# A change to a kernel

A Trainium2 kernel in raw Bass. Each change is traced through the code before it is run; then its result is given, and at the end why.

## The inputs

From the reference program:

~~~python
kernel_name = 'mk_gnn_resnorm_d4_gnn_r64_679e37'
~~~

The reference program's inputs, by name, type and shape:

~~~text
x: float32 [20000, 256]
src: int32 [5000]
dst: int32 [5000]
edge_attr_64: float32 [5000, 64]
L0_gnn_Wq: float32 [256, 256]
L0_gnn_bq: float32 [256]
L0_gnn_Wk: float32 [256, 256]
L0_gnn_bk: float32 [256]
L0_gnn_Wv: float32 [256, 256]
L0_gnn_bv: float32 [256]
L0_gnn_Wskip: float32 [256, 256]
L0_gnn_bskip: float32 [256]
L0_gnn_gamma: float32 [256]
L0_gnn_beta_ln: float32 [256]
L1_gnn_W: float32 [256, 256]
L1_gnn_W_e: float32 [64, 256]
L1_gnn_att_src: float32 [8, 32]
L1_gnn_att_dst: float32 [8, 32]
L1_gnn_att_edge: float32 [8, 32]
L1_gnn_bias: float32 [256]
L1_gnn_gamma: float32 [256]
L1_gnn_beta: float32 [256]
L2_gnn_W_in: float32 [256, 256]
L2_gnn_b_in: float32 [256]
L2_gnn_W_agg: float32 [3, 256, 256]
L2_gnn_W_self: float32 [3, 256, 256]
L2_gnn_b_hid: float32 [3, 256]
L2_gnn_W_out: float32 [256, 256]
L2_gnn_b_out: float32 [256]
L3_gnn_W1: float32 [256, 512]
L3_gnn_b1: float32 [512]
L3_gnn_W2: float32 [512, 512]
L3_gnn_b2: float32 [512]
L3_gnn_W3: float32 [512, 256]
L3_gnn_b3: float32 [256]
~~~

## The kernel

This version passes the check below. Parts that the changes do not touch are left out, as marked.

~~~python
from contextlib import ExitStack
import concourse.bass as bass
from concourse import mybir
F32 = mybir.dt.float32
I32 = mybir.dt.int32
U32 = mybir.dt.uint32
BF16 = mybir.dt.bfloat16
ALU = mybir.AluOpType
ACT = mybir.ActivationFunctionType
AX = mybir.AxisListType
P = 128
R = 125
J = 4
C = R * J
D = 256
DB = D // P
EPS = 1e-5
BIG = 1e30
def rows_of(table, n):
    return table[bass.ds(n * C, C), :].rearrange("(j p) d -> p j d", p=R)
def wide(row, j=J):
    return row.unsqueeze(1).broadcast_to([row.shape[0], j, row.shape[1]])
def wait(e, s, value):
    e.wait_ge(s, value)
    e.nop(nofuse=True)
def transposes(e, K, out, rows, blocks, width=P):
    for k in range(blocks):
        for j in range(J):
            last = e.transpose(out[0:width, k, j * R:(j + 1) * R],
                               rows[:, j, k * width:(k + 1) * width], K["ident"][0:R, 0:R])
    return last
def product_T(e, out, w, m, xT, blocks, first=True, last=True):
    for k in range(blocks):
        mm = e.matmul(out, w[:, k, m * P:(m + 1) * P], xT[:, k, :],
                      start=first and k == 0, stop=last and k == blocks - 1)
    return mm
def product_rows(e, out, w, xT, blocks, aggT=None, ident=None):
    for j in range(J):
        if aggT is None:
            for k in range(blocks):
                mm = e.matmul(out[0:R, j, :], xT[:, k, j * R:(j + 1) * R], w[:, k, :],
                              start=k == 0, stop=k == blocks - 1)
        else:
            for m in range(DB):
                half = out[0:R, j, m * P:(m + 1) * P]
                for k in range(blocks):
                    e.matmul(half, xT[:, k, j * R:(j + 1) * R], w[:, k, m * P:(m + 1) * P],
                             start=k == 0, stop=False)
                mm = e.matmul(half, aggT[:, m, j * R:(j + 1) * R], ident[:, :], start=False, stop=True)
    return mm
def agg_rows(e, out, aggT, ident):
    for j in range(J):
# ... lines 53 to 59 stand in the diff
    wait(e, L["s_stats"], t)
# ... lines 61 to 71 stand in the diff
    e.wait_ge(L["s_vare"], t)
    e.tensor_tensor(L["rstd"][:, :], L["vare"][:, :], K["mhalf"][:, :], ALU.pow).then_inc(L["s_rstd"], 1)
def ln_buffers(sb, sem, name):
    return dict(
        stats=sb(f"{name}_stats", [R, J, 6]), mv=sb(f"{name}_mv", [R, J, 2]),
        vare=sb(f"{name}_vare", [R, J]), rstd=sb(f"{name}_rstd", [R, J]),
        s_stats=sem(f"{name}_s_stats"), s_var=sem(f"{name}_s_var"),
        s_vare=sem(f"{name}_s_vare"), s_rstd=sem(f"{name}_s_rstd"))
def scopes(nc, ctx, name):
    def sb(n, s, d=F32):
        return ctx.enter_context(nc.sbuf_tensor(f"{name}_{n}", s, d))
    def ps(n, s, d=F32):
        return ctx.enter_context(nc.psum_tensor(f"{name}_{n}", s, d))
    sems = []
    def sem(n):
        sems.append(nc.alloc_semaphore(name=f"{name}_{n}"))
        return sems[-1]
    def done():
        if sems:
            nc.clear_and_free_semaphores(sems)
            nc.all_engine_barrier()
    ctx.callback(done)
    return sb, ps, sem
def load_constants(nc, K, A):
    mats = {"Wq": A["L0_gnn_Wq"], "Wk": A["L0_gnn_Wk"], "Wv": A["L0_gnn_Wv"], "Wskip": A["L0_gnn_Wskip"],
            "W": A["L1_gnn_W"], "W_in": A["L2_gnn_W_in"], "W_out": A["L2_gnn_W_out"],
            "W1": A["L3_gnn_W1"], "W2": A["L3_gnn_W2"], "W3": A["L3_gnn_W3"]}
    for l in range(3):
        mats[f"Wagg{l}"] = A["L2_gnn_W_agg"][l]
        mats[f"Wself{l}"] = A["L2_gnn_W_self"][l]
    cols = {"bq": A["L0_gnn_bq"], "bk": A["L0_gnn_bk"], "bv": A["L0_gnn_bv"], "b_in": A["L2_gnn_b_in"],
            "b1": A["L3_gnn_b1"], "b2": A["L3_gnn_b2"]}
    for l in range(3):
        cols[f"b_hid{l}"] = A["L2_gnn_b_hid"][l]
    rows = {"bskip": A["L0_gnn_bskip"], "gamma0": A["L0_gnn_gamma"], "beta0": A["L0_gnn_beta_ln"],
            "bias1": A["L1_gnn_bias"], "gamma1": A["L1_gnn_gamma"], "beta1": A["L1_gnn_beta"],
            "b_out": A["L2_gnn_b_out"], "b3": A["L3_gnn_b3"]}
    sb = K["sb"]
    for n, m in mats.items():
        K[n] = sb(n, [P, m.shape[0] // P, m.shape[1]])
    for n, m in cols.items():
        K[n] = sb(n, [P, m.shape[0] // P])
    for n, m in rows.items():
        K[n] = sb(n, [R, m.shape[0]])
    K["ident"] = sb("ident", [P, P])
    K["mhalf"] = sb("mhalf", [R, J])
    with ExitStack() as ctx:
        sem = scopes(nc, ctx, "const")[2]
        s_w, s_i0, s_i1 = sem("s_w"), sem("s_i0"), sem("s_i1")
        block = ctx.enter_context(nc.Block())
        @block.sync
        def _(e):
            for n, m in mats.items():
                e.dma_start(K[n][:, :, :], m.rearrange("(k p) n -> p k n", p=P)).then_inc(s_w, 16)
            for n, m in cols.items():
                e.dma_start(K[n][:, :], m.rearrange("(k p) -> p k", p=P),
                            allow_slow_non_contiguous=True).then_inc(s_w, 16)
            for n, m in rows.items():
                e.dma_start(K[n][:, :], m.unsqueeze(0).broadcast_to([R, m.shape[0]])).then_inc(s_w, 16)
            e.wait_ge(s_w, 16 * (len(mats) + len(cols) + len(rows)))
        @block.gpsimd
        def _(e):
            e.memset(K["mhalf"][:, :], -0.5)
            e.memset(K["ident"][:, :], 0.0).then_inc(s_i0, 1)
            e.wait_ge(s_i0, 1)
            e.affine_select(out=K["ident"][:, :], in_=K["ident"][:, :], compare_op=ALU.not_equal, fill=1.0,
                            base=0, pattern=[[-1, P]], channel_multiplier=1).then_inc(s_i1, 1)
def dense(nc, K, A, N):
    chunks = N // C
    RING = 2
    with ExitStack() as ctx:
        sb, ps, sem = scopes(nc, ctx, "dense")
        xr, xb, u = sb("xr", [R, J, D]), sb("xb", [R, J, D]), sb("u", [R, J, D])
        v = sb("v", [R, J, D])
        x1, x2, x3 = sb("x1", [R, J, D]), sb("x2", [R, J, D]), sb("x3", [R, J, D])
        t3, o, z = sb("t3", [R, J, D]), sb("o", [R, J, D]), sb("z", [R, J, D])
        xT, x2T, x3T = sb("xT", [P, DB, C]), sb("x2T", [P, DB, C]), sb("x3T", [P, DB, C])
        h = [sb(f"h{i}", [P, DB, C]) for i in range(2)]
        g1, g2 = sb("g1", [P, 2 * DB, C]), sb("g2", [P, 2 * DB, C])
        pF = ps("pF", [P, DB, 512])
        pG = ps("pG", [P, J, D])
        pO = ps("pO", [P, J, D])
# ... lines 154 to 163 stand in the diff
                                                sem("s_x3T"), sem("s_x3Tc"))
        s_z, s_za, s_zr, s_zb, s_out, s_st = (sem("s_z"), sem("s_za"), sem("s_zr"), sem("s_zb"),
                                              sem("s_out"), sem("s_st"))
        s_out0 = sem("s_out0")
        groups = [(K["W_in"], x2T, DB, m, K["b_in"], h[0], False) for m in range(DB)]
        for l in range(3):
            groups += [(K[f"Wself{l}"], h[l % 2], DB, m, K[f"b_hid{l}"], h[(l + 1) % 2], True)
                       for m in range(DB)]
        hL = h[1]
        G2 = len(groups)
        groups += [(K["W1"], x3T, DB, m, K["b1"], g1, True) for m in range(2 * DB)]
        groups += [(K["W2"], g1, 2 * DB, m, K["b2"], g2, True) for m in range(2 * DB)]
        G = len(groups)
        block = ctx.enter_context(nc.Block())
        @block.sync
        def _(e):
            e.dma_start(xr[:], rows_of(A["x"], 0)).then_inc(s_x, 16)
            with e.Fori(0, chunks - 1) as c:
                wait(e, s_t0, c + 1)
                e.dma_start(xr[:], rows_of(A["x"], c + 1)).then_inc(s_x, 16)
                wait(e, s_out, c + 1)
                e.dma_start(rows_of(A["out"], c), o[:]).then_inc(s_st, 16)
            e.wait_ge(s_out, chunks)
            e.dma_start(rows_of(A["out"], chunks - 1), o[:]).then_inc(s_st, 16)
            e.wait_ge(s_st, 16 * chunks + 1)
        def pe_front_x(e, c):
            wait(e, s_x, 16 * c + 16)
            transposes(e, K, pF, xr, DB).then_inc(s_xT, 1)
        def pe_front_skip(e, c):
            wait(e, s_xTc, c + 1)
            product_rows(e, pG, K["Wskip"], xT, DB).then_inc(s_skip, 1)
        def pe_front_x2(e, c):
            wait(e, s_x2, c + 1)
            transposes(e, K, pF, x2, DB).then_inc(s_x2T, 1)
        def pe_group(e, c, g):
            w, xin, nb, m, _, _, _ = groups[g]
            first_of_layer = g == 0 or groups[g - 1][1] is not xin
            wait(e, s_ev, c * G + (RING + g if first_of_layer else g + 1))
            product_T(e, ring[:, g % RING, 0:C], w, m, xin, nb).then_inc(s_mm, 1)
        def pe_back_1(e, c):
            wait(e, s_x2Tc, c + 1)
            for g in range(G2):
                pe_group(e, c, g)
            wait(e, s_ev, c * G + G2 + RING)
            product_rows(e, pO, K["W_out"], hL, DB).then_inc(s_o, 1)
        def pe_back_2(e, c):
            wait(e, s_x3, c + 1)
            transposes(e, K, pF, x3, DB).then_inc(s_x3T, 1)
            wait(e, s_x3Tc, c + 1)
            for g in range(G2, G):
                pe_group(e, c, g)
            wait(e, s_ev, c * G + G + RING)
            product_rows(e, pO, K["W3"], g2, 2 * DB).then_inc(s_z, 1)
        @block.tensor
        def _(e):
            pe_front_x(e, 0)
# ... lines 220 to 228 stand in the diff
            pe_back_2(e, chunks - 1)
        def act_evac(e, c, g):
            _, _, _, m, bias, out, relu = groups[g]
            e.wait_ge(s_mm, c * G + g + 1)
            e.activation(out[:, m, :], ring[:, g % RING, 0:C], ACT.Relu if relu else ACT.Identity,
                         bias=bias[:, m:m + 1]).then_inc(s_ev, 1)
        def act_front_x(e, c):
            e.wait_ge(s_xT, c + 1)
            e.activation(xT[:, :, :], pF[:, :, 0:C], ACT.Copy).then_inc(s_xTc, 1)
        def act_gelu(e, c):
            e.wait_ge(s_u, c + 1)
            e.activation(v[:, :, :], u[:, :, :], ACT.Gelu).then_inc(s_g, 1)
        def act_front_x2(e, c):
            e.wait_ge(s_x2T, c + 1)
            e.activation(x2T[:, :, :], pF[:, :, 0:C], ACT.Copy).then_inc(s_x2Tc, 1)
        @block.scalar
        def _(e):
            e.sem_inc(s_ev, RING)
            act_front_x(e, 0)
            act_gelu(e, 0)
            act_front_x2(e, 0)
            def act_back_1(c):
                for g in range(G2):
                    act_evac(e, c, g)
            def act_back_2(c):
                e.wait_ge(s_x3T, c + 1)
                e.activation(x3T[:, :, :], pF[:, :, 0:C], ACT.Copy).then_inc(s_x3Tc, 1)
                for g in range(G2, G):
                    act_evac(e, c, g)
            def act_final(c):
# ... lines 259 to 267 stand in the diff
            act_back_1(chunks - 1)
            act_back_2(chunks - 1)
            act_final(chunks - 1)
        def dve_front_u(e, c):
# ... lines 272 to 287 stand in the diff
            e.tensor_tensor(t3[:, :, :], pO[0:R, :, :], wide(K["b_out"][:, :]), ALU.add).then_inc(s_oa, 1)
            e.wait_ge(s_oa, c + 1)
            e.tensor_tensor(t3[:, :, :], t3[:, :, :], x2[:, :, :], ALU.add).then_inc(s_ob, 1)
            e.wait_ge(s_ob, c + 1)
            ln_vector(e, K, LB, 2 * c + 1, t3, x3).then_inc(s_x3, 1)
        def dve_back_2(e, c):
            e.drain()
            e.wait_ge(s_z, c + 1)
            e.tensor_tensor(z[:, :, :], pO[0:R, :, :], wide(K["b3"][:, :]), ALU.add).then_inc(s_za, 1)
            e.wait_ge(s_zr, c + 1)
            e.tensor_tensor(t3[:, :, :], z[:, :, :], x3[:, :, :], ALU.add).then_inc(s_zb, 1)
            e.wait_ge(s_zb, c + 1)
            ln_vector(e, K, LB, 2 * c + 2, t3, z).then_inc(s_out0, 1)
# ... lines 301 to 346 stand in the diff
            ln_pool(e, K, LB, 2 * (chunks - 1) + 2)
            pool_out(chunks - 1)
TILES = 40
U = 8
FAR = 1 << 17
def column_loop(e, K, body):
    with e.Fori(0, TILES // U) as i:
        body(i)
def rank_edges(nc, K, A, name, key, table):
    E = key.shape[0]
    with ExitStack() as ctx:
        sb, ps, sem = scopes(nc, ctx, name)
        keyI, keyF = sb("keyI", [R, E], I32), sb("keyF", [R, E])
        count, before = sb("count", [R, 2 * E]), sb("before", [R, 2 * E], BF16)
        less = sb("less", [R, E], BF16)
        srcC, dstC, keyC = sb("srcC", [R, TILES], I32), sb("dstC", [R, TILES], I32), sb("keyC", [R, TILES])
        rank, rankU = sb("rank", [R, TILES]), sb("rankU", [R, TILES], U32)
        pay = sb("pay", [R, TILES, 4], I32)
        idx8, pay8 = sb("idx8", [R, U], U32), sb("pay8", [R, U, 4], I32)
        s_ld, s_count, s_pos, s_rank, s_c8, s_sc = (sem("s_ld"), sem("s_count"), sem("s_pos"),
                                                    sem("s_rank"), sem("s_c8"), sem("s_sc"))
        block = ctx.enter_context(nc.Block())
        @block.sync
        def _(e):
            e.dma_start(keyI[:], key.unsqueeze(0).broadcast_to([R, E])).then_inc(s_ld, 16)
            for c, a in ((srcC, A["src"]), (dstC, A["dst"])):
                e.dma_start(c[:], a.rearrange("(t p) -> p t", p=R), allow_slow_non_contiguous=True)\
                    .then_inc(s_ld, 16)
        @block.vector
        def _(e):
            e.wait_ge(s_ld, 48)
            e.tensor_copy(keyF[:], keyI[:])
            e.tensor_copy(keyC[:], (srcC if key is A["src"] else dstC)[:])
            e.wait_ge(s_pos, 1)
            e.tensor_copy(pay[:, :, 0], srcC[:])
            e.tensor_copy(pay[:, :, 1], dstC[:])
            e.wait_ge(s_count, 1)
            e.tensor_scalar(before[:], count[:], float(E), 0.5, ALU.is_lt, ALU.mult)
            e.drain()
            with e.Fori(0, TILES) as t:
                e.scalar_tensor_tensor(out=less[:], in0=keyF[:], scalar=keyC[:, bass.ds(t, 1)],
                                       in1=before[:, bass.ds(t * (-R) + E, E)], op0=ALU.subtract,
                                       op1=ALU.is_lt, accum_out=rank[:, bass.ds(t, 1)])
                e.drain()
            e.tensor_copy(rankU[:], rank[:]).then_inc(s_rank, 1)
        @block.gpsimd
        def _(e):
            e.memset(pay[:], 0)
            e.drain()
            e.iota(pay[:, :, 2], pattern=[[R, TILES]], base=0, channel_multiplier=1).then_inc(s_pos, 1)
            e.iota(count[:], pattern=[[1, 2 * E]], base=0, channel_multiplier=-1,
                   allow_small_or_imprecise_dtypes=True).then_inc(s_count, 1)
            e.wait_ge(s_rank, 1)
            def body(i):
                e.tensor_copy(idx8[:], rankU[:, bass.ds(i * U, U)])
                e.tensor_copy(pay8[:], pay[:, bass.ds(i * U, U), :]).then_inc(s_c8, 1)
                wait(e, s_c8, i + 1)
                for k in range(U):
                    e.indirect_dma_start(table, bass.IndirectOffsetOnAxis(ap=idx8[:, k:k + 1], axis=0),
                                         pay8[:, k, :], None).then_inc(s_sc, 16)
                wait(e, s_sc, i * (16 * U) + 16 * U)
            column_loop(e, K, body)
def load_sorted(nc, K, A, S):
    with ExitStack() as ctx:
        sb, ps, sem = scopes(nc, ctx, "sorted")
        rows = [sb(f"rows{i}", [R, TILES, 4], I32) for i in range(2)]
        keyT = [sb(f"keyT{i}", [TILES, R]) for i in range(2)]
        pk = ps("pk", [P, 2, 512])
        zero = sb("zero", [R, 4 * K["N"] // R])
        s_ld, s_col, s_T, s_Tc, s_st, s_z, s_ord = (sem("s_ld"), sem("s_col"), sem("s_T"), sem("s_Tc"),
                                                    sem("s_st"), sem("s_z"), sem("s_ord"))
        block = ctx.enter_context(nc.Block())
        @block.sync
        def _(e):
            for i in range(2):
                e.dma_start(rows[i][:], S["edges"][i].rearrange("(t p) w -> p t w", p=R)).then_inc(s_ld, 16)
            e.wait_ge(s_z, 1)
            e.dma_start(S["nodes"].rearrange("(p a) w -> p (a w)", p=R), zero[:]).then_inc(s_st, 16)
            e.wait_ge(s_Tc, 1)
            for i in range(2):
# ... lines 427 to 451 left out
        sb, ps, sem = scopes(nc, ctx, name)
# ... lines 453 to 465 left out
def node_maps(nc, K, A, S):
    E, N = K["E"], K["N"]
    with ExitStack() as ctx:
        sb, ps, sem = scopes(nc, ctx, "maps")
# ... lines 470 to 493 left out
        def _(e):
# ... lines 495 to 497 left out
            for i in range(2):
                if i:
                    e.wait_ge(s_c, 1)
                e.tensor_tensor_scan(cnt[:], seg[i][:, 0:E], one[:, 0:1].broadcast_to([P, E]), 0.0,
                                     ALU.mult, ALU.add).then_inc(s_cnt, 1)
            e.wait_ge(s_c, 2)
            e.wait_ge(s_pos, 1)
            for i in range(2):
# ... lines 506 to 509 left out
                e.tensor_scalar(atF[:], (K["dstF"][0] if i == 0 else K["srcF"][1])[:], 2.0, float(i),
                                ALU.mult, ALU.add)
                e.drain()
                e.scalar_tensor_tensor(out=atF[:], in0=same[i][:], scalar=float(FAR), in1=atF[:],
                                       op0=ALU.mult, op1=ALU.add)
# ... lines 515 to 519 left out
            def map1(n, out):
                a, b = info[n][:, :, 0], info[n][:, :, 2]
                e.tensor_tensor(tmp[0][:], a, b, ALU.subtract)
                e.tensor_scalar(tmp[1][:], a, 0.0, None, ALU.is_gt)
                e.drain()
                e.scalar_tensor_tensor(out=tmp[2][:], in0=tmp[0][:], scalar=-float(E), in1=tmp[1][:],
                                       op0=ALU.add, op1=ALU.mult)
# ... lines 527 to 532 left out
            def map2(n, out):
                a, b = info[n][:, :, 0], info[n][:, :, 2]
                e.tensor_tensor(tmp[0][:], b, a, ALU.subtract)
                e.tensor_scalar(tmp[1][:], b, 0.0, None, ALU.is_gt)
                e.drain()
                e.scalar_tensor_tensor(out=tmp[2][:], in0=tmp[0][:], scalar=float(E), in1=tmp[1][:],
                                       op0=ALU.add, op1=ALU.mult)
# ... lines 540 to 551 left out
            e.scalar_tensor_tensor(out=tmp[0][:], in0=same[0][:], scalar=float(FAR), in1=K["dstF"][0][:],
                                   op0=ALU.mult, op1=ALU.add)
# ... lines 554 to 558 left out
            e.scalar_tensor_tensor(out=tmp[3][:], in0=tmp[2][:], scalar=float(FAR), in1=K["srcF"][1][:],
                                   op0=ALU.mult, op1=ALU.add)
# ... lines 561 to 566 left out
            e.tensor_tensor(K["norm3"][:], tmp[2][:], tmp[3][:], ALU.mult)
            e.tensor_tensor(K["self3"][:], tmp[3][:], tmp[3][:], ALU.mult)
# ... lines 569 to 614 left out
def att_weights(nc, K, A):
    with ExitStack() as ctx:
        sb, ps, sem = scopes(nc, ctx, "att")
        We = sb("We", [64, D])
        att = {n: sb(n, [P, D]) for n in ("src", "dst", "edge")}
# ... lines 620 to 622 left out
        drams = {"src": A["L1_gnn_att_src"], "dst": A["L1_gnn_att_dst"], "edge": A["L1_gnn_att_edge"]}
# ... lines 624 to 630 left out
        def _(e):
            e.wait_ge(s_ld, 64)
            for n, out in (("src", K["WAs"]), ("dst", K["WAd"])):
                e.drain()
                e.tensor_tensor(prod[:], K["W"][:, :, :], att[n][:].unsqueeze(1).broadcast_to([P, DB, D]), ALU.mult)
# ... lines 636 to 638 left out
            e.tensor_tensor(prod[0:64, 0, :], We[:], att["edge"][0:64, :], ALU.mult)
# ... lines 640 to 660 left out
def edge_scan(e, seg, n, src, agg, carry, blocks):
    for k in range(blocks):
        e.tensor_tensor_scan(agg[:, k, :], seg[:, bass.ds(n * C, C)], src[:, k, 0:C], carry[:, k:k + 1],
                             ALU.mult, ALU.add)
    e.drain()
    return e.tensor_copy(carry[:, 0:blocks], agg[:, :, C - 1])
def times_columns(e, rows, col, n, width):
    return e.tensor_tensor(rows[:], rows[:], col[:, bass.ds(n * J, J)].unsqueeze(2).broadcast_to([R, J, width]),
                           ALU.mult)
def scores0(nc, K, A, S, alpha):
    with ExitStack() as ctx:
        sb, ps, sem = scopes(nc, ctx, "sc0")
# ... lines 673 to 730 left out
        def _(e):
            with e.Fori(0, n_chunks) as n:
                e.wait_ge(s_q, n + 1)
                for m in range(DB):
                    v = e.scalar_tensor_tensor(out=prod[:, m, :], in0=p[3][:, m, 0:C], scalar=K["bk"][:, m:m + 1],
                                               in1=qT[:, m, :], op0=ALU.add, op1=ALU.mult)
                v.then_inc(s_pr, 1)
                e.wait_ge(s_al, n + 1)
                e.tensor_scalar(alpha[0:4, bass.ds(n * C, C)], p[1][0:4, 0, 0:C], 0.125, None, ALU.mult)\
# ... lines 740 to 742 left out
        sb, ps, sem = scopes(nc, ctx, "sc1")
# ... lines 744 to 801 left out
def softmax(nc, K, name, H, seg, alpha, adst):
    E = K["E"]
    with ExitStack() as ctx:
        sb, ps, sem = scopes(nc, ctx, name)
# ... lines 806 to 812 left out
        def _(e):
            e.tensor_scalar(fr, sg, 1.0, BIG, ALU.subtract, ALU.mult)
            if adst is not None:
                ad = adst[0:H, :]
                e.tensor_tensor(mm, sg[:, 1:E + 1], ad, ALU.mult)
                e.drain()
                e.tensor_tensor(mm, ad, mm, ALU.subtract)
                e.drain()
                e.tensor_tensor_scan(ad[:, ::-1], sg[:, E:0:-1], mm[:, ::-1], 0.0, ALU.mult, ALU.add)
# ... lines 822 to 824 left out
                e.scalar_tensor_tensor(out=al, in0=al, scalar=0.2, in1=al, op0=ALU.mult, op1=ALU.max)
# ... lines 826 to 830 left out
            e.tensor_tensor(al, al, mm, ALU.subtract).then_inc(s_sub, 1)
            e.wait_ge(s_exp, 1)
            e.tensor_tensor_scan(mm, sg[:, 0:E], al, 0.0, ALU.mult, ALU.add)
# ... lines 834 to 840 left out
            e.tensor_tensor(al, al, mm, ALU.mult)
# ... lines 842 to 845 left out
def layer0_rows(nc, K, A, S, seg, attn):
    with ExitStack() as ctx:
        sb, ps, sem = scopes(nc, ctx, "l0")
        ow, xb, u, v, x1 = (sb(n, [R, J, D]) for n in ("ow", "xb", "u", "v", "x1"))
# ... lines 850 to 853 left out
        L = ln_buffers(sb, sem, "l0")
        s_go, s_idx, s_row, s_lin, s_T, s_Tc, s_ex, s_ag, s_r, s_u, s_g, s_n, s_xb, s_ga, s_t, s_x1, s_st = (
            sem(n) for n in ("s_go", "s_idx", "s_row", "s_lin", "s_T", "s_Tc", "s_ex", "s_ag", "s_r", "s_u",
                             "s_g", "s_n", "s_xb", "s_ga", "s_t", "s_x1", "s_st"))
# ... lines 858 to 861 left out
        def _(e):
            for base, msg in parts:
                with e.Fori(base, base + half) as n:
# ... lines 865 to 867 left out
                    wait(e, s_x1, n + 1)
                    e.dma_start(rows_of(S["X1"], n), x1[:]).then_inc(s_st, 16)
                    wait(e, s_st, n * 16 + 16)
        @block.gpsimd
        def _(e):
            for base, msg in parts:
                with e.Fori(base, base + half) as n:
# ... lines 875 to 877 left out
                    e.tensor_tensor(xb[:], ow[:], wide(K["beta0"][:, :]), ALU.add).then_inc(s_xb, 1)
                    ln_pool(e, K, L, 2 * n + 1)
                    e.wait_ge(s_n, n + 1)
                    e.tensor_tensor(u[:], u[:], wide(K["gamma0"][:, :]), ALU.mult).then_inc(s_ga, 1)
                    e.wait_ge(s_xb, n + 1)
                    e.wait_ge(s_ga, n + 1)
                    e.tensor_tensor(u[:], u[:], xb[:], ALU.add).then_inc(s_t, 1)
                    ln_pool(e, K, L, 2 * n + 2)
# ... lines 886 to 902 left out
        def _(e):
            with e.Fori(0, 2 * half) as n:
                e.wait_ge(s_T, n + 1)
                e.activation(owT[:], pT[:, :, 0:C], ACT.Copy).then_inc(s_Tc, 1)
                e.wait_ge(s_u, n + 1)
                e.activation(v[:], u[:], ACT.Gelu).then_inc(s_g, 1)
        @block.vector
        def _(e):
            e.memset(carry[:], 0.0)
            e.drain()
            for base, msg in parts:
                with e.Fori(base, base + half) as n:
                    if msg:
                        wait(e, s_ex, n + 1)
                        e.wait_ge(s_lin, n * 16 + 16)
                        e.tensor_tensor(vT[:], vT[:], pE[:, :, 0:C], ALU.mult)
# ... lines 919 to 921 left out
                    e.tensor_tensor(u[:], pR[0:R, :, :], wide(K["bskip"][:, :]), ALU.add).then_inc(s_u, 1)
                    e.wait_ge(s_g, n + 1)
                    ln_vector(e, K, L, 2 * n + 1, v, u).then_inc(s_n, 1)
                    e.wait_ge(s_t, n + 1)
                    ln_vector(e, K, L, 2 * n + 2, u, x1).then_inc(s_x1, 1)
                    e.drain()
def layer1_rows(nc, K, A, S, seg, attn):
    with ExitStack() as ctx:
        sb, ps, sem = scopes(nc, ctx, "l1")
        x1, xb, u, v, x2, h = (sb(n, [R, J, D]) for n in ("x1", "xb", "u", "v", "x2", "h"))
# ... lines 932 to 935 left out
        L = ln_buffers(sb, sem, "l1")
        s_b, s_lin, s_ex, s_ag, s_r, s_y, s_ya, s_xb, s_n, s_ga, s_t, s_x2, s_T, s_Tc, s_h, s_hc, s_st = (
            sem(n) for n in ("s_b", "s_lin", "s_ex", "s_ag", "s_r", "s_y", "s_ya", "s_xb", "s_n", "s_ga",
                             "s_t", "s_x2", "s_T", "s_Tc", "s_h", "s_hc", "s_st"))
# ... lines 940 to 944 left out
        def _(e):
            e.dma_start(b_in[:], A["L2_gnn_b_in"].unsqueeze(0).broadcast_to([R, D])).then_inc(s_b, 16)
            for base, msg in parts:
                with e.Fori(base, base + half) as n:
                    e.dma_start(x1[:], rows_of(S["X1"], n)).then_inc(s_lin, 16)
                    if msg:
                        e.dma_start(vT[:], S["V"][bass.ds(n, 1)].rearrange("o p k c -> p (o k) c")).then_inc(s_v, 16)
                    wait(e, s_x2, n + 1)
                    e.dma_start(rows_of(S["X2"], n), x2[:]).then_inc(s_st, 16)
# ... lines 954 to 957 left out
        def _(e):
            for base, msg in parts:
                with e.Fori(base, base + half) as n:
                    wait(e, s_lin, n * 16 + 16)
                    e.tensor_tensor(u[:], x1[:], wide(K["bias1"][:, :]), ALU.add).then_inc(s_y, 1)
                    e.tensor_tensor(xb[:], x1[:], wide(K["beta1"][:, :]), ALU.add).then_inc(s_xb, 1)
                    ln_pool(e, K, L, 2 * n + 1)
                    e.wait_ge(s_n, n + 1)
                    e.tensor_tensor(v[:], v[:], wide(K["gamma1"][:, :]), ALU.mult).then_inc(s_ga, 1)
                    e.wait_ge(s_xb, n + 1)
                    e.wait_ge(s_ga, n + 1)
                    e.tensor_tensor(v[:], v[:], xb[:], ALU.add).then_inc(s_t, 1)
                    ln_pool(e, K, L, 2 * n + 2)
        @block.tensor
        def _(e):
            for base, msg in parts:
                with e.Fori(base, base + half) as n:
# ... lines 975 to 982 left out
                    e.wait_ge(s_x2, n + 1)
                    transposes(e, K, pT, x2, DB).then_inc(s_T, 1)
# ... lines 985 to 992 left out
        def _(e):
# ... lines 994 to 996 left out
            for base, msg in parts:
                with e.Fori(base, base + half) as n:
                    if msg:
                        wait(e, s_ex, n + 1)
                        e.wait_ge(s_v, n * 16 + 16)
                        e.tensor_tensor(vT[:], vT[:], pE[:, :, 0:C], ALU.mult)
# ... lines 1003 to 1005 left out
                        e.wait_ge(s_y, n + 1)
                        e.tensor_tensor(u[:], u[:], pR[0:R, :, :], ALU.add)
                        e.drain()
                    else:
                        wait(e, s_y, n + 1)
                    ln_vector(e, K, L, 2 * n + 1, u, v).then_inc(s_n, 1)
                    e.wait_ge(s_t, n + 1)
                    ln_vector(e, K, L, 2 * n + 2, v, x2).then_inc(s_x2, 1)
                    e.wait_ge(s_h, n + 1)
                    e.tensor_tensor(h[:], pR[0:R, :, :], wide(b_in[:, :]), ALU.add).then_inc(s_hc, 1)
                    e.drain()
def layer2_rows(nc, K, A, S, seg, l):
    tail = l == 2
    with ExitStack() as ctx:
        sb, ps, sem = scopes(nc, ctx, f"l2{l}")
        ow, ms, h, x2, u, x3 = (sb(n, [R, J, D]) for n in ("ow", "ms", "h", "x2", "u", "x3"))
# ... lines 1022 to 1027 left out
        L = ln_buffers(sb, sem, "l2")
        s_b, s_go, s_idx, s_own, s_x2, s_msg, s_w, s_T, s_M, s_Tc, s_ag, s_r, s_b1, s_h, s_hT, s_hTc, s_o, s_x3, s_st = (
            sem(n) for n in ("s_b", "s_go", "s_idx", "s_own", "s_x2", "s_msg", "s_w", "s_T", "s_M", "s_Tc",
# ... lines 1031 to 1037 left out
        def _(e):
            e.dma_start(bias[:], A["L2_gnn_b_hid"][l].unsqueeze(0).broadcast_to([R, D])).then_inc(s_b, 16)
            for base, msg in parts:
                with e.Fori(base, base + half) as n:
# ... lines 1042 to 1044 left out
                    if tail and not msg:
                        e.dma_start(x2[:], rows_of(S["X2"], n)).then_inc(s_x2, 16)
# ... lines 1047 to 1054 left out
        def _(e):
            for base, msg in parts:
                with e.Fori(base, base + half) as n:
                    wait(e, s_go, n + 1)
                    if msg:
# ... lines 1060 to 1064 left out
                        if tail:
                            gather(e, S["X2"], K["ownB"], idxb[2], x2, m, s_idx, m * g + 2, s_x2G)
                    if tail:
                        ln_pool(e, K, L, n + 1)
# ... lines 1069 to 1107 left out
        def _(e):
# ... lines 1109 to 1111 left out
            for base, msg in parts:
                with e.Fori(base, base + half) as n:
# ... lines 1114 to 1120 left out
                    e.tensor_tensor(u[:], pR[0:R, :, :], wide(bias[:, :]), ALU.add).then_inc(s_b1, 1)
                    if tail:
                        wait(e, s_o, n + 1)
                        e.tensor_tensor(u[:], pR2[0:R, :, :], wide(K["b_out"][:, :]), ALU.add)
                        e.drain()
                        rows_there(e, n, base, msg, s_x2, s_x2G)
                        e.tensor_tensor(u[:], u[:], x2[:], ALU.add)
                        e.drain()
                        ln_vector(e, K, L, n + 1, u, x3).then_inc(s_x3, 1)
                    e.drain()
def layer3_rows(nc, K, A, S, seg, l):
    with ExitStack() as ctx:
        sb, ps, sem = scopes(nc, ctx, f"l3{l}")
# ... lines 1134 to 1148 left out
        L = ln_buffers(sb, sem, "l3")
        s_b, s_go, s_idx, s_own, s_x3, s_msg, s_w, s_T, s_M, s_ag, s_tT, s_r, s_b1, s_g, s_gT, s_gTc, s_z, s_zc, s_st, s_out = (
            sem(n) for n in ("s_b", "s_go", "s_idx", "s_own", "s_x3", "s_msg", "s_w", "s_T", "s_M", "s_ag",
                             "s_tT", "s_r", "s_b1", "s_g", "s_gT", "s_gTc", "s_z", "s_zc", "s_st", "s_out"))
# ... lines 1153 to 1155 left out
        src = [S["X3"], S["G"], S["Z"]][l]
        vec = [A["L3_gnn_b1"], A["L3_gnn_b2"], A["L3_gnn_b3"]][l]
        G = 16 * J
# ... lines 1159 to 1171 left out
        def _(e):
            e.dma_start(bias[:], vec.unsqueeze(0).broadcast_to([R, vec.shape[0]])).then_inc(s_b, 16)
            for base, msg in parts:
                with e.Fori(base, base + half) as n:
                    e.sem_inc(s_go, 1)
                    if not (msg and l == 0):
                        e.dma_start(ow[:], rows_of(src, n)).then_inc(s_own, 16)
                    if l == 2 and not msg:
                        e.dma_start(x3[:], rows_of(S["X3"], n)).then_inc(s_x3, 16)
                    if l == 0:
                        wait(e, s_g, n + 1)
# ... lines 1183 to 1191 left out
        def _(e):
            for base, msg in parts:
                with e.Fori(base, base + half) as n:
                    wait(e, s_go, n + 1)
                    if l < 2 and msg:
                        g_ = 1 + (l == 0)
                        gather(e, src, K["m2s"] if l == 0 else K["m1s"], idxb[0], ms, n, s_idx, n * g_ + 1, s_msg)
                        if l == 0:
                            gather(e, src, K["ownA"], idxb[1], ow, n, s_idx, n * g_ + 2, s_ownG)
                    if l == 2:
                        if msg:
                            gather(e, src, K["m1s"], idxb[0], ms, n, s_idx, 3 * n + 1, s_msg)
# ... lines 1204 to 1209 left out
                        ln_pool(e, K, L, n + 1)
# ... lines 1211 to 1216 left out
        def _(e):
            for base, msg in parts:
                with e.Fori(base, base + half) as n:
# ... lines 1220 to 1239 left out
                    if l == 1:
                        e.wait_ge(s_g, n + 1)
# ... lines 1242 to 1245 left out
        def _(e):
            with e.Fori(0, 2 * half) as n:
                e.wait_ge(s_b1, n + 1)
                e.activation(g[:], u[:], ACT.Relu).then_inc(s_g, 1)
# ... lines 1250 to 1254 left out
        def _(e):
# ... lines 1256 to 1258 left out
            for base, msg in parts:
                with e.Fori(base, base + half) as n:
# ... lines 1261 to 1279 left out
                    else:
# ... lines 1281 to 1286 left out
                        e.tensor_tensor(u[:], ow[:], wide(bias[:, :]), ALU.add).then_inc(s_b1, 1)
                        wait(e, s_g, n + 1)
# ... lines 1289 to 1291 left out
                        ln_vector(e, K, L, n + 1, u, z).then_inc(s_out, 1)
                    e.drain()
def build(nc, A):
    K = {}
    N, _ = A["x"].shape
    E = A["src"].shape[0]
# ... lines 1298 to 1300 left out
    S = dict(
# ... lines 1302 to 1307 left out
        G=scratch("G", [2 * E, 2 * D]), Z=scratch("Z", [2 * E, D]))
    with ExitStack() as ctx:
# ... lines 1310 to 1322 left out
        rank_edges(nc, K, A, "rank0", A["dst"], S["edges"][0])
        rank_edges(nc, K, A, "rank1", A["src"], S["edges"][1])
# ... lines 1325 to 1349 left out
_INS = ['x', 'src', 'dst', 'edge_attr_64', 'L0_gnn_Wq', 'L0_gnn_bq', 'L0_gnn_Wk', 'L0_gnn_bk', 'L0_gnn_Wv',
# ... lines 1351 to 1371 left out
~~~

## The check

Each version is built for the chip and then run in the instruction-level simulator with its race detector on. The run must end, and the outputs must be finite and agree with the reference within bounds. A version can fail by a data race, a semaphore race, a deadlock, NaN or inf, wrong values, a read of memory that it has not written, or a refusal by the build. The simulator fills memory that was never written with NaN and refuses most reads of bytes that still belong to an earlier tile.

## Change 1, to the kernel above

~~~diff
--- before.py
+++ after.py
@@ -53,7 +53,7 @@
         for k in range(DB):
             mm = e.transpose(out[0:R, j, k * P:(k + 1) * P], aggT[:, k, j * R:(j + 1) * R], ident[:, :])
     return mm
-def ln_vector(e, K, L, t, src, dst):
+def ln_stats(e, L, t, src):
     for j in range(J):
         ins = e.bn_stats(L["stats"][:, j, :], src[:, j, :])
     ins.then_inc(L["s_stats"], 1)
@@ -61,11 +61,25 @@
     for j in range(J):
         ins = e.bn_aggr(L["mv"][:, j, :], L["stats"][:, j, :])
     ins.then_inc(L["s_var"], 1)
+def ln_scale(e, L, t, src, dst):
     e.wait_ge(L["s_rstd"], t)
     for j in range(J):
         ins = e.tensor_scalar(dst[:, j, :], src[:, j, :], L["mv"][:, j, 0:1], L["rstd"][:, j:j + 1],
                               ALU.subtract, ALU.mult)
     return ins
+def ln_affine(e, L, t, src, gamma, plus, dst):
+    for j in range(J):
+        e.scalar_tensor_tensor(out=dst[:, j, :], in0=src[:, j, :], scalar=L["mv"][:, j, 0:1], in1=gamma[:, :],
+                               op0=ALU.subtract, op1=ALU.mult)
+    e.drain()
+    e.wait_ge(L["s_rstd"], t)
+    for j in range(J):
+        ins = e.scalar_tensor_tensor(out=dst[:, j, :], in0=dst[:, j, :], scalar=L["rstd"][:, j:j + 1],
+                                     in1=plus[:, j, :], op0=ALU.mult, op1=ALU.add)
+    return ins
+def ln_vector(e, K, L, t, src, dst):
+    ln_stats(e, L, t, src)
+    return ln_scale(e, L, t, src, dst)
 def ln_pool(e, K, L, t):
     wait(e, L["s_var"], t)
     e.tensor_scalar(L["vare"][:, :], L["mv"][:, :, 1], EPS, None, ALU.add).then_inc(L["s_vare"], 1)
@@ -154,10 +168,8 @@
         ring = ps("ring", [P, RING, 512])
         LF, LB = ln_buffers(sb, sem, "front"), ln_buffers(sb, sem, "back")
         s_x, s_xT, s_xTc, s_skip = sem("s_x"), sem("s_xT"), sem("s_xTc"), sem("s_skip")
-        s_u, s_g, s_n0, s_xb0, s_ga0, s_t0 = (sem("s_u"), sem("s_g"), sem("s_n0"), sem("s_xb0"),
-                                              sem("s_ga0"), sem("s_t0"))
-        s_x1, s_y, s_xb1, s_n1, s_ga1, s_t1 = (sem("s_x1"), sem("s_y"), sem("s_xb1"), sem("s_n1"),
-                                               sem("s_ga1"), sem("s_t1"))
+        s_u, s_g, s_xb0, s_t0 = sem("s_u"), sem("s_g"), sem("s_xb0"), sem("s_t0")
+        s_x1, s_y, s_xb1, s_t1 = sem("s_x1"), sem("s_y"), sem("s_xb1"), sem("s_t1")
         s_x2, s_x2T, s_x2Tc = sem("s_x2"), sem("s_x2T"), sem("s_x2Tc")
         s_mm, s_ev = sem("s_mm"), sem("s_ev")
         s_o, s_oa, s_ob, s_x3, s_x3T, s_x3Tc = (sem("s_o"), sem("s_oa"), sem("s_ob"), sem("s_x3"),
@@ -220,9 +232,9 @@
             pe_front_skip(e, 0)
             pe_front_x2(e, 0)
             with e.Fori(0, chunks - 1) as c:
-                pe_back_1(e, c)
                 pe_front_x(e, c + 1)
                 pe_front_skip(e, c + 1)
+                pe_back_1(e, c)
                 pe_back_2(e, c)
                 pe_front_x2(e, c + 1)
             pe_back_1(e, chunks - 1)
@@ -259,9 +271,9 @@
                 e.wait_ge(s_za, c + 1)
                 e.activation(z[:, :, :], z[:, :, :], ACT.Relu).then_inc(s_zr, 1)
             with e.Fori(0, chunks - 1) as c:
-                act_back_1(c)
                 act_front_x(e, c + 1)
                 act_gelu(e, c + 1)
+                act_back_1(c)
                 act_back_2(c)
                 act_final(c)
                 act_front_x2(e, c + 1)
@@ -272,16 +284,22 @@
             e.drain()
             e.wait_ge(s_skip, c + 1)
             e.tensor_tensor(u[:, :, :], pG[0:R, :, :], wide(K["bskip"][:, :]), ALU.add).then_inc(s_u, 1)
-        def dve_front(e, c):
-            e.drain()
+        def dve_front_1(e, c):
             e.wait_ge(s_g, c + 1)
-            ln_vector(e, K, LF, 4 * c + 1, v, u).then_inc(s_n0, 1)
+            ln_stats(e, LF, 4 * c + 1, v)
+            wait(e, s_xb0, c + 1)
+            ln_affine(e, LF, 4 * c + 1, v, K["gamma0"], xb, u).then_inc(s_t0, 1)
             e.wait_ge(s_t0, c + 1)
             ln_vector(e, K, LF, 4 * c + 2, u, x1).then_inc(s_x1, 1)
+        def dve_front_2(e, c):
+            e.wait_ge(s_x1, c + 1)
+            e.tensor_tensor(v[:, :, :], x1[:, :, :], wide(K["bias1"][:, :]), ALU.add).then_inc(s_y, 1)
             e.wait_ge(s_y, c + 1)
-            ln_vector(e, K, LF, 4 * c + 3, u, v).then_inc(s_n1, 1)
+            ln_stats(e, LF, 4 * c + 3, v)
+            wait(e, s_xb1, c + 1)
+            ln_affine(e, LF, 4 * c + 3, v, K["gamma1"], xb, u).then_inc(s_t1, 1)
             e.wait_ge(s_t1, c + 1)
-            ln_vector(e, K, LF, 4 * c + 4, v, x2).then_inc(s_x2, 1)
+            ln_vector(e, K, LF, 4 * c + 4, u, x2).then_inc(s_x2, 1)
         def dve_back_1(e, c):
             e.drain()
             e.wait_ge(s_o, c + 1)
@@ -301,46 +319,40 @@
         @block.vector
         def _(e):
             dve_front_u(e, 0)
-            dve_front(e, 0)
+            dve_front_1(e, 0)
+            dve_front_2(e, 0)
             with e.Fori(0, chunks - 1) as c:
+                dve_front_u(e, c + 1)
+                dve_front_1(e, c + 1)
                 dve_back_1(e, c)
-                dve_front_u(e, c + 1)
-                dve_front(e, c + 1)
+                dve_front_2(e, c + 1)
                 dve_back_2(e, c)
             dve_back_1(e, chunks - 1)
             dve_back_2(e, chunks - 1)
         @block.gpsimd
         def _(e):
             e.sem_inc(s_st, 1)
-            def pool_front(c):
+            def pool_front_1(c):
                 e.drain()
                 e.wait_ge(s_x, 16 * c + 16)
                 e.tensor_tensor(xb[:, :, :], xr[:, :, :], wide(K["beta0"][:, :]), ALU.add).then_inc(s_xb0, 1)
                 ln_pool(e, K, LF, 4 * c + 1)
-                e.wait_ge(s_n0, c + 1)
-                e.tensor_tensor(u[:, :, :], u[:, :, :], wide(K["gamma0"][:, :]), ALU.mult).then_inc(s_ga0, 1)
-                e.wait_ge(s_ga0, c + 1)
-                e.wait_ge(s_xb0, c + 1)
-                e.tensor_tensor(u[:, :, :], u[:, :, :], xb[:, :, :], ALU.add).then_inc(s_t0, 1)
                 ln_pool(e, K, LF, 4 * c + 2)
+            def pool_front_2(c):
                 e.wait_ge(s_x1, c + 1)
-                e.tensor_tensor(u[:, :, :], x1[:, :, :], wide(K["bias1"][:, :]), ALU.add).then_inc(s_y, 1)
                 e.tensor_tensor(xb[:, :, :], x1[:, :, :], wide(K["beta1"][:, :]), ALU.add).then_inc(s_xb1, 1)
                 ln_pool(e, K, LF, 4 * c + 3)
-                e.wait_ge(s_n1, c + 1)
-                e.tensor_tensor(v[:, :, :], v[:, :, :], wide(K["gamma1"][:, :]), ALU.mult).then_inc(s_ga1, 1)
-                e.wait_ge(s_ga1, c + 1)
-                e.wait_ge(s_xb1, c + 1)
-                e.tensor_tensor(v[:, :, :], v[:, :, :], xb[:, :, :], ALU.add).then_inc(s_t1, 1)
                 ln_pool(e, K, LF, 4 * c + 4)
             def pool_out(c):
                 e.wait_ge(s_out0, c + 1)
                 wait(e, s_st, 16 * c + 1)
                 e.tensor_copy(o[:, :, :], z[:, :, :]).then_inc(s_out, 1)
-            pool_front(0)
+            pool_front_1(0)
+            pool_front_2(0)
             with e.Fori(0, chunks - 1) as c:
+                pool_front_1(c + 1)
                 ln_pool(e, K, LB, 2 * c + 1)
-                pool_front(c + 1)
+                pool_front_2(c + 1)
                 ln_pool(e, K, LB, 2 * c + 2)
                 pool_out(c)
             ln_pool(e, K, LB, 2 * (chunks - 1) + 1)
~~~

### Trace

1. The diff, hunk by hunk.
 - `ln_vector` is split into `ln_stats` (buffers `stats`, `mv`, semaphores `s_stats`, `s_var`) and `ln_scale` (waits `s_rstd`). A new `ln_affine` makes two `scalar_tensor_tensor` passes over `src`, `gamma`, `plus`, `dst`, reading `mv` and `rstd`.
 - `dense` drops `s_n0`, `s_ga0`, `s_n1`, `s_ga1`.
 - PE loop: `pe_front_x`, `pe_front_skip` for c+1 move ahead of `pe_back_1(c)`. This touches `pF`, `pG`, `xr`, `xT`.
 - ACT loop: `act_front_x`, `act_gelu` move ahead of `act_back_1`.
 - DVE front becomes `dve_front_1` and `dve_front_2`, touching `u`, `v`, `xb`, `x1`, `x2`, `s_t0`, `s_y`, `s_t1`.
 - DVE and Pool loops interleave the two halves with the back half. Pool keeps the two `xb` adds and `ln_pool`.

2. Arithmetic. The first pass gives (v − mean)·gamma, the second multiplies by `rstd` and adds `xb` = x + beta. That equals the old LN·gamma + xb. In layer 1, `v` = x1 + bias1 is normalised, scaled by gamma1 and added to x1 + beta1, then normalised into `x2`. Shapes: `gamma[:, :]` is [R, 256], `plus[:, j, :]` is [R, 256], scalars are [R, 1] fp32. All are in SBUF starting at partition 0, so both tensor inputs start in one quadrant. The formula is unchanged.

3. Is `mv` ready when `ln_affine` reads it? `ln_stats` ends with four `bn_aggr` into `mv`, the last incrementing `s_var`. Then comes `wait(e, s_xb0, c + 1)`, and then a `scalar_tensor_tensor` with `scalar=L["mv"][:, j, 0:1]`. The old path waited on `s_rstd`, which Pool raises only after its `s_var` wait, so the read followed `bn_aggr`. Now `s_xb0` is raised by Pool's add before `ln_pool(4c+1)`, so it says nothing of `bn_aggr`. There is no DVE drain and no DVE wait on `s_var`. The nop inside `wait` is a sequencer instruction. The Trainium skill's VectorE page says that the per-op pipeline flush does not make a same-engine read-after-write safe, with a [P,1] statistic used as scalar operand as its stale case, and that a semaphore or one intervening DVE op removes it.

4. Refining step 3: for each j, the write of `mv[:, j]` and its read have three other DVE ops between them (for j=0, `bn_aggr` 1, 2, 3). On silicon the measured staleness would probably not show. By declared ordering, however, nothing connects the two accesses. The same function guards `stats` at the same distance with `wait(e, L["s_stats"], t)`, and `ln_affine` itself drains before rereading `dst`. This is an unordered pair. The `s_xb1` wait in `dve_front_2` leaves the same gap for t = 4c+3.

5. Is `pF` still ordered between PE and ACT? Before the loop PE runs `pe_front_x2(e, 0)`: it writes `pF` with the transposes of `x2` and raises `s_x2T` to 1. ACT then does `e.wait_ge(s_x2T, 1)` and reads `pF[:, :, 0:C]` into `x2T`, raising `s_x2Tc` to 1.
 Trip c=0 of PE now opens with `pe_front_x(e, 1)`: `wait(e, s_x, 32)`, then transposes of `xr` into the same `pF`.
 `s_x` reaches 32 when the second load lands. Sync issues that load after `s_t0` ≥ 1, which DVE raises in `dve_front_1(0)`, well before `x2` exists. So `s_x` does not imply ACT's read. The line that ordered it, `wait(e, s_x2Tc, c + 1)` in `pe_back_1`, now stands after `pe_front_x` and `pe_front_skip`.
 PE can therefore begin overwriting both `pF` banks right after its x2 transposes, at about the time ACT starts reading them.

6. Does any other wait close that gap? `pe_front_x2(0)` waits `s_x2` before its own write, which precedes ACT's read. Between that write and the `pe_front_x(1)` write PE meets only the `s_x` wait. ACT's program order (`act_front_x2(0)` before `act_front_x(1)`) restrains ACT, not PE. `pe_front_skip` waits `s_xTc`, but after the write. The gap stays open.
 A middle trip repeats it: trip c−1 ends with `pe_front_x2(c)`, trip c opens with `pe_front_x(c+1)`, whose `s_x` value 16(c+1)+16 comes from a load behind `s_t0` ≥ c+1, raised before `s_x2` ≥ c+1. The last trip, c = chunks−2, is the same.
 The PSUM page of the Trainium skill adds that a TensorE write and a ScalarE read on one bank and quadrant at once are a collision with a hardware error. `x2T` could also receive transposes of x instead of x2.

7. Other `pF` uses. `pe_back_2(c)` writes it after `pe_front_skip` waited `s_xTc`, so ACT's `xT` read is done. `pe_front_x2(c+1)` follows the `s_x3Tc` wait. Both close.

8. `xr` reload. `s_t0` now comes from DVE, after it waited `s_xb0` (Pool's read of `xr`) and `s_g`, which chains back through `s_u`, `s_skip`, `s_xTc` to `s_xT`, the PE read. It closes.

9. `xb` reuse. Pool rewrites it for xb1 after `s_x1`, which follows DVE's `s_t0` wait on the affine. Pool's next-chunk rewrite follows `ln_pool(4c+4)`, whose `s_var` comes after DVE's `s_t1` wait. It closes.

10. `u`, `v`, `x2`. ACT's gelu(c+1) writes `v` only after `s_u`, and `dve_front_u` drains first. DVE writes `u` in the affine after `s_g`. `x2` is rewritten in `dve_front_2(c+1)`, after `dve_back_1(c)` read it and after `s_o`, which is beyond the x2 transposes. These close.

11. Deadlock. For c=0, PE's `s_x` ≥ 32 needs only `s_t0` ≥ 1. DVE `front_u(1)` needs `s_skip` ≥ 2, which PE gives before `pe_back_1(0)`, with ACT serving `act_front_x(1)` and gelu first. Pool's order LF 5, 6, then LB 1, then LF 7, 8, then LB 2 matches DVE's `front_1`, `back_1`, `front_2`, `back_2`. No cycle is found. The removed semaphores have no remaining wait in the printed lines.

12. Weighing. The `mv` read in `dve_front_1(0)` is met first in time, and counts if same-engine reads need a declared order. The stronger fault is `pF`: a cross-engine write after read with no semaphore between, present on every trip and likely to overlap in fact. Wrong values could follow, but the unordered access comes first. The forecast is a data race.

Verdict before the run: it fails with a data race (chance of passing: 3 in 100).

### Result

The version failed with a data race.

~~~text
RaceCondition: Single-core race (core 0)
READ(dense_front_mv) without proper synchronization with prior op WRITE(dense_front_mv) which is DVE instruction #180, but this READ is only synchronized with DVE instructions through #179.
Prior Instruction I-1720 : DVE BNStatsAggregate out=[dt.float32@dense_front_mv_set:[[8, 125], [1, 2]]] in=[dt.float32@dense_front_stats_set:[[24, 125], [1, 6]]] 
Current Instruction I-1726 : DVE TensorScalarPtr out=[dt.float32@dense_u_set:[[1024, 125], [1, 256]]] in=[dt.float32@dense_v_set:[[1024, 125], [1, 256]], dt.float32@dense_front_mv_set:[[8, 125], [1, 1]], dt.float32@k_gamma0_set:[[256, 125], [1, 256]]] op0=AluOpType.subtract reverse0=False op1=AluOpType.mult reverse1=False apply_transpose=False is_tensor_scalar_addr=False is_scalar_tensor_tensor=True is_tensor_tensor_scan=False negate_second_output=False 
~~~

## Trying a fix

Steps 3 and 4 found this: I-1720 is a `bn_aggr` writing `dense_front_mv` as DVE #180, and I-1726, the first pass of `ln_affine`, is synchronised only through #179. The `pF` overwrite of steps 5 and 6 stands behind it and needs its own wait.

~~~diff
--- before.py
+++ after.py
@@ -69,4 +69,5 @@
     return ins
 def ln_affine(e, L, t, src, gamma, plus, dst):
+    wait(e, L["s_var"], t)
     for j in range(J):
         e.scalar_tensor_tensor(out=dst[:, j, :], in0=src[:, j, :], scalar=L["mv"][:, j, 0:1], in1=gamma[:, :],
@@ -233,4 +234,5 @@
             pe_front_x2(e, 0)
             with e.Fori(0, chunks - 1) as c:
+                wait(e, s_x2Tc, c + 1)
                 pe_front_x(e, c + 1)
                 pe_front_skip(e, c + 1)
~~~

The last `bn_aggr` raises `s_var` to `t`, so both uses of `ln_affine` now read `mv` after all four writes. PE overwrites `pF` only after ACT has copied `x2` out, and `act_front_x2` precedes `act_front_x` in ACT's order, so the new wait makes no cycle. Buffer reuse of `u`, `v`, `xb` and `pO` recounts as ordered. What remains is a reordered pair in lines left out or a rounding difference, which weighs little. Chance of passing: 89 in 100.

The patched version passed the check.

The pass confirms that both waits together satisfy the check; the patched version was not run on a chip. The patch cures both missing orders and keeps the reorder and the early `gamma` pass. It gives up starting the transposes of the next `xr` before ACT has copied `x2`. The `pF` hunk was not tested alone, so its need rests on the code. Inside the loop the wait at the head of `pe_back_1` now repeats it.

## Why change 1 failed

The message shows the deciding rule: a DVE read of an earlier DVE write needs completion synchronisation, not issue order. Before the change the read came after `e.wait_ge(L["s_rstd"], t)`, a count that Pool raises only after its own `s_var` wait.

For this pair only the checker objects, as far as measurements go: three ops stand between each write and its read, and the VectorE page has one op remove the staleness. That page adds that AWS's compiler treats a same-engine read-after-write as needing a semaphore.

The trace in hindsight. The forecast was right. Step 3 decided it, and step 4 counted the distance correctly.

Step 12 is false in part: `pF` is "present on every trip and likely to overlap in fact". The missing order is on every trip, but overlap is likely only at c=0. From c=1 the load behind `pe_front_x(c+1)` is also issued after the preceding trip's `wait(e, s_out, ...)`, which step 6 omits. That delays PE but does not order it after ACT's read.

The result settles the `mv` doubt of steps 3 and 4. No run showed the `pF` fault of steps 5 and 6 by itself. The patched version does not have it: `wait(e, s_x2Tc, c + 1)` now precedes `pe_front_x`, as the wait in `pe_back_1` did before the reorder.

To carry over. When a fused step moves a statistic's first read ahead of the semaphore that used to guard it, check that a drain, or a wait whose count is raised after that statistic's last write, still stands before the read. When stages are reordered, check whether a wait in the displaced stage was also guarding a buffer that the moved stage overwrites.
